# Rebalancing the quantised conv and dense pipeline: level rounding on ScalarE, bias add on VectorE, residual add on GpSimd, a reordered weight prologue and a split last tile

A Trainium2 kernel in raw Bass, reviewed for correctness before it was run.

## The reference

~~~python
import numpy as np
import jax
import jax.numpy as jnp
def _softmax(x, axis=-1):
    return jax.nn.softmax(x, axis=axis)
def _gelu(x):
    return jax.nn.gelu(x, approximate=True)
def _silu(x):
    return jax.nn.silu(x)
def _sigmoid(x):
    return jax.nn.sigmoid(x)
def _layernorm(x, axis=-1, eps=1e-05):
    m = jnp.mean(x, axis=axis, keepdims=True)
    v = jnp.var(x, axis=axis, keepdims=True)
    return (x - m) / jnp.sqrt(v + eps)
def _scatter_add(tgt, idx, src, axis=0):
    return tgt.at[idx].add(src)
def _segment_sum(src, seg, n):
    return jax.ops.segment_sum(src, seg, n)
kernel_name = 'mk_adaln_ffn_d1_seqx_r4_39654d'
def setup_inputs(seed: int=0):
    np.random.seed(seed)
    _w = jnp.asarray
    def _rec_inputs():
        import jax
        import jax.numpy as jnp
        _rk = jax.random.key(seed)
        x = -0.000125 + 0.9999 * jax.random.normal(jax.random.fold_in(_rk, 1), (64, 64, 1024), jnp.float32)
        _lenS = 64 - jax.random.randint(jax.random.fold_in(_rk, 7), (64,), 0, max(1, 64 // 4) + 1, jnp.int32)
        _lenS2 = 64 - jax.random.randint(jax.random.fold_in(_rk, 8), (64,), 0, max(1, 64 // 4) + 1, jnp.int32)
        cond_128 = 0.0061147 + 1.02565 * jax.random.normal(jax.random.fold_in(_rk, 11), (64, 128), jnp.float32)
        fside_S_0 = -0.022604 + 0.987366 * jax.random.normal(jax.random.fold_in(_rk, 12), (64,), jnp.float32)
        return (x, cond_128, fside_S_0)
    x, cond_128, fside_S_0 = _rec_inputs()
    def _L0_cond_setup():
        import jax, jax.numpy as jnp
        import numpy as np
        from jax import lax
        N, C_IN, L = (32, 64, 1024)
        C_OUT, K, GROUPS = (64, 9, 4)
        C_DIM, PAD, STRIDE = (128, 4, 1)
        key = jax.random.key(seed)
        k1, k2, k3, k4, k5 = jax.random.split(key, 5)
        x = jax.random.normal(k1, (N, C_IN, L), dtype=jnp.float32)
        c = jax.random.normal(k2, (N, C_DIM), dtype=jnp.float32)
        weight = jax.random.normal(k3, (C_OUT, C_IN // GROUPS, K), dtype=jnp.float32)
        c_weight = jax.random.normal(k4, (C_OUT, C_DIM), dtype=jnp.float32)
        bias = jax.random.normal(k5, (C_OUT,), dtype=jnp.float32)
        return {'x': x, 'c': c, 'weight': weight, 'c_weight': c_weight, 'bias': bias}
    _L0_cond_all = _L0_cond_setup()
    _L0_cond_in = {k: v for k, v in _L0_cond_all.items() if k in ('weight', 'c_weight')}
    del _L0_cond_all
    def _L0_ffn_setup():
        import jax, jax.numpy as jnp
        import numpy as np
        def _fake_quant(x, bits, axis):
            bound = float(2 ** (bits - 1) - 1)
            absmax = jax.lax.stop_gradient(jnp.max(jnp.abs(x), axis=axis, keepdims=True))
            scale = absmax / bound
            scale = jnp.where(scale == 0.0, jnp.ones_like(scale), scale)
            s = x / scale
            clipped = jnp.clip(s, -bound, bound)
            rounded = clipped + jax.lax.stop_gradient(jnp.round(clipped) - clipped)
            return rounded * scale
        key = jax.random.key(seed)
        k1, k2, k3 = jax.random.split(key, 3)
        B, S, D, F = (4, 512, 1024, 1024)
        x = jax.random.normal(k1, (B, S, D), dtype=jnp.float32)
        kernel = jax.random.normal(k2, (D, F), dtype=jnp.float32) / np.sqrt(D)
        bias = jax.random.normal(k3, (F,), dtype=jnp.float32) * 0.01
        return {'x': x, 'kernel': kernel, 'bias': bias}
    _L0_ffn_all = _L0_ffn_setup()
    _L0_ffn_in = {k: v for k, v in _L0_ffn_all.items() if k in ('kernel', 'bias')}
    del _L0_ffn_all
    return {'x': x, 'cond_128': cond_128, 'fside_S_0': fside_S_0, 'L0_cond_weight': _L0_cond_in['weight'], 'L0_cond_c_weight': _L0_cond_in['c_weight'], 'L0_ffn_kernel': _L0_ffn_in['kernel'], 'L0_ffn_bias': _L0_ffn_in['bias']}
def reference(x, cond_128, fside_S_0, L0_cond_weight, L0_cond_c_weight, L0_ffn_kernel, L0_ffn_bias):
    import jax
    import jax.numpy as jnp
    def _L0_cond_ref(x, c, weight, c_weight, bias):
        import jax, jax.numpy as jnp
        import numpy as np
        from jax import lax
        N, C_IN, L = (32, 64, 1024)
        C_OUT, K, GROUPS = (64, 9, 4)
        C_DIM, PAD, STRIDE = (128, 4, 1)
        out = lax.conv_general_dilated(x, weight, window_strides=(STRIDE,), padding=[(PAD, PAD)], dimension_numbers=('NCH', 'OIH', 'NCH'), feature_group_count=GROUPS)
        ctx = jnp.einsum('nd,od->no', c, c_weight)
        out = out + ctx[:, :, None] + bias[None, :, None]
        return out
    def _L0_ffn_ref(x, kernel, bias):
        import jax, jax.numpy as jnp
        import numpy as np
        def _fake_quant(x, bits, axis):
            bound = float(2 ** (bits - 1) - 1)
            absmax = jax.lax.stop_gradient(jnp.max(jnp.abs(x), axis=axis, keepdims=True))
            scale = absmax / bound
            scale = jnp.where(scale == 0.0, jnp.ones_like(scale), scale)
            s = x / scale
            clipped = jnp.clip(s, -bound, bound)
            rounded = clipped + jax.lax.stop_gradient(jnp.round(clipped) - clipped)
            return rounded * scale
        xq = _fake_quant(x, bits=8, axis=-1)
        kq = _fake_quant(kernel, bits=8, axis=0)
        y = jnp.einsum('bsd,df->bsf', xq, kq)
        bq16 = _fake_quant(bias, bits=16, axis=-1)
        y = y + bq16[None, None, :]
        out = _fake_quant(y, bits=8, axis=-1)
        return out
    x = x + _L0_ffn_ref(_L0_cond_ref(x, cond_128, L0_cond_weight, L0_cond_c_weight, fside_S_0), L0_ffn_kernel, L0_ffn_bias)
    return x
_drawn_inputs = setup_inputs
def setup_inputs(seed=0):
    import zlib
    import numpy as np
    out = dict(_drawn_inputs(seed))
    spreads = {}
    factors = {'L0_ffn_bias': 52.705}
    for name, (base, spread) in spreads.items():
        noise = np.random.default_rng([zlib.crc32(name.encode()), seed]).standard_normal(out[name].shape)
        drawn = base * np.exp(spread * noise) if base else spread * noise
        out[name] = jnp.asarray(drawn.astype(out[name].dtype))
    for name, factor in factors.items():
        out[name] = (out[name] * factor).astype(out[name].dtype)
    return out
~~~

## The kernel before

This version passed the check below.

~~~python
from contextlib import ExitStack
import concourse.bass as bass
from concourse import mybir
ALU = mybir.AluOpType
ACT = mybir.ActivationFunctionType
F32 = mybir.dt.float32
F32R = mybir.dt.float32r
BF16 = mybir.dt.bfloat16
I16 = mybir.dt.int16
AX_X = mybir.AxisListType.X
P = 128
N, C, L = 64, 64, 1024
GROUPS, TAPS, C_DIM = 4, 9, 128
CG = C // GROUPS
Q = P // CG
BLOCKS = L // Q
WIN = BLOCKS + 1
PAD = TAPS // 2
NS = P // CG
TILES = N // NS * GROUPS
F = 1024
HALF = 512
NH = HALF // BLOCKS
JH = HALF // P
TINY = 2.0 ** -126
LAG = (2, 4)
TAIL = LAG[1] + 1
XWIN, XSPLIT, LEVELS, YRING, ORING, RSRING = 4, 3, 6, 5, 4, 8
KB = F // P
K_INT = 4
ACT_K = (1, 3, 5, 7)
def build(nc, xw, xr, wt, cond_t, cw_t, cond_bias, ker, bias, out):
    with ExitStack() as ctx:
        def sb(name, shape, dt):
            return ctx.enter_context(nc.sbuf_tensor(name, shape, dt))
        def ps(name, shape, dt=F32):
            return ctx.enter_context(nc.psum_tensor(name, shape, dt))
        def sem(name):
            return ctx.enter_context(nc.semaphore(name))
        ident = sb("ident", [P, P], F32)
        ident_b = sb("ident_b", [P, P], BF16)
        ones = sb("ones", [P, P], F32)
        mask = sb("mask", [P, NS], F32)
        same = sb("same", [P, CG], F32)
        same_b = sb("same_b", [P, Q, CG], F32)
        warm = sb("warm", [P, 2], F32)
        select = sb("select", [P, N], F32R)
        w_raw = sb("w_raw", [P, 2, Q, GROUPS, CG], F32)
        w_hi = sb("w_hi", [P, 2, GROUPS, Q, CG], F32R)
        w_lo = sb("w_lo", [P, 2, GROUPS, Q, CG], F32R)
        condt = sb("condt", [C_DIM, N], F32)
        cond2 = sb("cond2", [C_DIM, 2, N], F32)
        cwt = sb("cwt", [C_DIM, C], F32)
        cbias = sb("cbias", [1, C], F32)
        ctx_r = sb("ctx_r", [P, C], F32R)
        ctx2 = sb("ctx2", [P, GROUPS, Q, CG], F32R)
        k_raw = sb("k_raw", [P, KB, Q * P], F32)
        k_max = sb("k_max", [P, KB], F32)
        k_scale = sb("k_scale", [P, KB], F32)
        k_inv = sb("k_inv", [P, KB], F32)
        k_int = sb("k_int", [P, K_INT, Q * P], I16)
        k_scale_b = sb("k_scale_b", [P, F], F32)
        kq = sb("kq", [P, Q, F], BF16)
        b_row = sb("b_row", [P, F], F32)
        b_stat = sb("b_stat", [P, 4], F32)
        b_int = sb("b_int", [P, F], I16)
        bq = sb("bq", [P, F], F32)
        xwin = sb("xwin", [P, XWIN, NS * WIN], F32)
        x_hi = sb("x_hi", [P, XSPLIT, NS, WIN], F32R)
        x_lo = sb("x_lo", [P, XSPLIT, NS, WIN], F32R)
        col_max = sb("col_max", [P, 2, NS, Q], F32)
        scale8 = sb("scale8", [P, 2, NS], F32)
        inv8 = sb("inv8", [P, 2, NS], F32)
        picked = sb("picked", [P, 2, NS], F32)
        row_scale = sb("row_scale", [P, RSRING], F32)
        a_int = sb("a_int", [P, 2, NS * BLOCKS], I16)
        a_t = sb("a_t", [P, LEVELS, Q, NS, CG], BF16)
        y = sb("y", [P, YRING, F], F32)
        y_max = sb("y_max", [P, 2], F32)
        y_scale = sb("y_scale", [P, 2], F32)
        y_inv = sb("y_inv", [P, 2], F32)
        y_int = sb("y_int", [P, 2, F], I16)
        o_sb = sb("o_sb", [P, ORING, F], F32)
        conv_ps = ps("conv_ps", [P, 2, 2, HALF])
        dense_ps = ps("dense_ps", [P, 2, HALF])
        small_ps = ps("small_ps", [P, HALF])
        spread_ps = small_ps[:, 0:NS * Q]
        cmax_ps = small_ps[:, NS * Q:NS * Q + NS]
        rmax_ps = small_ps[:, NS * Q + NS:NS * Q + 2 * NS]
        turn_ps = ps("turn_ps", [P, NS, P], I16)
        s = {name: sem(name) for name in (
            "cond_in", "b_in", "ones_made", "ident_made", "ident_b_made", "warm_made",
            "mask_made", "same_made", "same_b_made", "select_made", "cond_made", "ctx_mm",
            "ctx_rounded", "ctx_made", "w_hi_made", "w_lo_made",
            "k_max_made", "k_scale_made", "k_inv_made", "k_rounded_dve", "k_rounded_act",
            "k_turned", "k_taken", "b_max_made", "b_scale_made", "b_inv_made",
            "b_rounded", "b_made",
            "hi_made", "lo_made", "conv_made", "col_max_made", "col_max_masked",
            "max_spread", "row_max_made", "scale_made", "picked_made", "inv_made", "a_rounded", "a_turned",
            "a_made", "dense_made0", "dense_made1", "scaled0", "scaled1", "biased0", "biased1",
            "y_max_made", "y_scale_made", "y_inv_made", "y_rounded", "y_dequantised")}
        w_in = [sem(f"w_in{i}") for i in range(2)]
        xwin_in = [sem(f"xwin_in{i}") for i in range(XWIN)]
        k_in = [sem(f"k_in{i}") for i in range(KB // 2)]
        summed = [sem(f"summed{i}") for i in range(ORING)]
        stored = [sem(f"stored{i}") for i in range(ORING)]
        block = ctx.enter_context(nc.Block())
        def wait(eng, name, value):
            if value > 0:
                eng.wait_ge(s[name] if isinstance(name, str) else name, value)
        def there(t):
            return 0 <= t < TILES
        def half(h):
            return slice(h * HALF, (h + 1) * HALF)
        def nth(t, ring):
            return 16 * (t // ring + 1)
        def k_bank(user):
            return dense_ps[:, user % 2, :]
        K_USERS = (0, 1, 2, 3, "scale0", 4, 5, 6, 7, "scale1")
        def k_taken_of(what):
            return K_USERS.index(what) + 1 if what in K_USERS else 0
        @block.sync
        def _(sp):
            def load_k(pair):
                sp.dma_start(k_raw[:, 2 * pair:2 * pair + 2, :],
                             ker[2 * pair:2 * pair + 2].rearrange("f p d -> p f d")
                             ).then_inc(k_in[pair], 16)
            def load_xwin(t):
                wait(sp, "lo_made", t - XWIN + 1)
                sp.dma_start(xwin[:, t % XWIN, :], xw[t]).then_inc(xwin_in[t % XWIN], 16)
            for ch in range(2):
                sp.dma_start(w_raw[:, ch].rearrange("p q g o -> p (q g o)"), wt[ch]
                             ).then_inc(w_in[ch], 16)
            load_xwin(0)
            load_k(0)
            load_k(1)
            load_xwin(1)
            load_k(2)
            load_k(3)
            load_xwin(2)
            sp.dma_start(b_row[:], bias.partition_broadcast(P)).then_inc(s["b_in"], 16)
            load_xwin(3)
            for k in range(1, TILES + TAIL + 1):
                if XWIN <= k + XWIN - 1 < TILES:
                    load_xwin(k + XWIN - 1)
                t = k - TAIL
                if there(t):
                    at = t % ORING
                    sp.wait_ge(summed[at], nth(t, ORING))
                    sp.dma_start(out[t], o_sb[:, at, :]).then_inc(stored[at], 16)
            for at in range(ORING):
                sp.wait_ge(stored[at], 16 * (TILES // ORING))
        @block.gpsimd
        def _(pool):
            pool.memset(ones[:], 1.0).then_inc(s["ones_made"], 1)
            pool.wait_ge(s["ones_made"], 1)
            pool.affine_select(out=ident[:], in_=ones[:], compare_op=ALU.is_equal, fill=0.0,
                               base=0, pattern=[[-1, P]], channel_multiplier=1
                               ).then_inc(s["ident_made"], 1)
            def split_w(ch):
                pool.wait_ge(s["w_hi_made"], ch + 1)
                pool.tensor_tensor(w_lo[:, ch], w_raw[:, ch].rearrange("p q g o -> p g q o"),
                                   w_hi[:, ch].bitcast(F32), ALU.subtract
                                   ).then_inc(s["w_lo_made"], 1)
            def split(t):
                wait(pool, "hi_made", t + 1)
                wait(pool, "conv_made", t - XSPLIT + 1)
                at = t % XSPLIT
                pool.tensor_tensor(x_lo[:, at].rearrange("p n b -> p (n b)"),
                                   xwin[:, t % XWIN, :],
                                   x_hi[:, at].bitcast(F32).rearrange("p n b -> p (n b)"),
                                   ALU.subtract).then_inc(s["lo_made"], 1)
            def add_bias(t, h):
                wait(pool, "b_made", 1)
                wait(pool, f"scaled{h}", t + 1)
                at = t % YRING
                pool.tensor_tensor(y[:, at, half(h)], y[:, at, half(h)], bq[:, half(h)],
                                   ALU.add).then_inc(s[f"biased{h}"], 1)
            def add_x(t):
                wait(pool, "y_dequantised", t + 1)
                at = t % ORING
                pool.dma_start(o_sb[:, at, :], xr[t], accum_op=ALU.add).then_inc(summed[at], 16)
            for ch in range(2):
                split_w(ch)
            for t in range(2):
                split(t)
            for k in range(TILES + TAIL + 1):
                if there(k + 2):
                    split(k + 2)
                for h in range(2):
                    if there(k - LAG[h]):
                        add_bias(k - LAG[h], h)
                if there(k - TAIL):
                    add_x(k - TAIL)
        @block.scalar
        def _(act):
            act.dma_start(condt[:], cond_t).then_inc(s["cond_in"], 16)
            act.dma_start(cwt[:], cw_t).then_inc(s["cond_in"], 16)
            act.dma_start(cbias[:], cond_bias.unsqueeze(0)).then_inc(s["cond_in"], 16)
            act.wait_ge(s["ones_made"], 1)
            act.activation(warm[:], ones[:, 0:2], ACT.Copy, scale=ones[:, 2:3]
                           ).then_inc(s["warm_made"], 1)
            act.wait_ge(s["ident_made"], 1)
            act.copy(ident_b[:], ident[:]).then_inc(s["ident_b_made"], 1)
            for part in range(2):
                rows = slice(part * N, (part + 1) * N)
                act.copy(select[rows, :], ident[rows, rows]).then_inc(s["select_made"], 1)
            act.wait_ge(s["cond_in"], 48)
            act.copy(cond2[:], condt[:].unsqueeze(1).to_broadcast([C_DIM, 2, N])
                     ).then_inc(s["cond_made"], 1)
            for ch in range(2):
                act.wait_ge(w_in[ch], 16)
                act.copy(w_hi[:, ch], w_raw[:, ch].rearrange("p q g o -> p g q o")
                         ).then_inc(s["w_hi_made"], 1)
            def round_x(t):
                wait(act, xwin_in[t % XWIN], nth(t, XWIN))
                wait(act, "conv_made", t - XSPLIT + 1)
                wait(act, "lo_made", t - XSPLIT + 1)
                act.copy(x_hi[:, t % XSPLIT].rearrange("p n b -> p (n b)"),
                         xwin[:, t % XWIN, :]).then_inc(s["hi_made"], 1)
            def k_round(fb):
                act.wait_ge(s["k_inv_made"], fb // 2 + 1)
                wait(act, "k_taken", k_taken_of(fb - K_INT))
                act.activation(k_int[:, fb % K_INT], k_raw[:, fb, :], ACT.Copy,
                               scale=k_inv[:, fb:fb + 1]).then_inc(s["k_rounded_act"], 1)
            def k_take(user):
                act.wait_ge(s["k_turned"], user + 1)
                what = K_USERS[user]
                if what in ("scale0", "scale1"):
                    ins = act.copy(k_scale_b[:, half(int(what[-1]))], k_bank(user))
                else:
                    ins = act.copy(kq[:, :, what * P:(what + 1) * P],
                                   k_bank(user).bitcast(I16).rearrange("b (q f) -> b q f", q=Q))
                ins.then_inc(s["k_taken"], 1)
            def bias_levels():
                act.wait_ge(s["b_inv_made"], 1)
                act.activation(b_int[:], b_row[:], ACT.Copy, scale=b_stat[:, 2:3]
                               ).then_inc(s["b_rounded"], 1)
                act.wait_ge(s["b_rounded"], 1)
                act.activation(bq[:], b_int[:], ACT.Copy, scale=b_stat[:, 1:2]
                               ).then_inc(s["b_made"], 1)
            def take_levels(t):
                wait(act, "a_turned", t + 1)
                wait(act, "dense_made0", t - LEVELS + 1)
                wait(act, "dense_made1", t - LEVELS + 1)
                act.copy(a_t[:, t % LEVELS].rearrange("b q j o -> b j q o"),
                         turn_ps[:].rearrange("b j (q o) -> b j q o", q=Q)
                         ).then_inc(s["a_made"], 1)
            def quantise(t):
                at, o_at = t % 2, t % ORING
                wait(act, "y_inv_made", t + 1)
                wait(act, "y_dequantised", t - 1)
                act.activation(y_int[:, at], y[:, t % YRING, :], ACT.Copy,
                               scale=y_inv[:, at:at + 1]).then_inc(s["y_rounded"], 1)
                if t >= ORING:
                    act.wait_ge(stored[o_at], nth(t - ORING, ORING))
                wait(act, "y_rounded", t + 1)
                act.activation(o_sb[:, o_at, :], y_int[:, at], ACT.Copy,
                               scale=y_scale[:, at:at + 1]).then_inc(s["y_dequantised"], 1)
            round_x(0)
            k_round(1)
            k_take(0)
            k_take(1)
            round_x(1)
            k_round(3)
            k_take(2)
            k_take(3)
            k_take(4)
            for k in range(TILES + TAIL):
                if there(k - 1):
                    take_levels(k - 1)
                if there(k + 2):
                    round_x(k + 2)
                if k < 2:
                    k_round(5 + 2 * k)
                    k_take(5 + 2 * k)
                    k_take(6 + 2 * k)
                if k == 2:
                    k_take(9)
                if k == 2:
                    bias_levels()
                if there(k - TAIL):
                    quantise(k - TAIL)
        @block.tensor
        def _(pe):
            pe.wait_ge(s["cond_made"], 1)
            pe.matmul(small_ps[:, 0:C], cond2[:].rearrange("d p n -> d (p n)"), cwt[:],
                      start=True, stop=False)
            pe.matmul(small_ps[:, 0:C], ones[0:1, :], cbias[:], start=False, stop=True
                      ).then_inc(s["ctx_mm"], 1)
            def conv(t):
                at, g, n0 = t % 2, t % GROUPS, t // GROUPS * NS
                x_at = t % XSPLIT
                wait(pe, "a_rounded", t - 1)
                wait(pe, "hi_made", t + 1)
                for hs in range(2):
                    ns = slice(n0 + hs * NH, n0 + (hs + 1) * NH)
                    mm = pe.matmul(
                        conv_ps[:, at, hs, :].rearrange("p (n b) -> p n b", n=NH),
                        ctx2[:, g].rearrange("k q o -> k (q o)"),
                        select[:, ns].unsqueeze(2).to_broadcast([P, NH, BLOCKS]),
                        start=True, stop=False, skip_group_check=True)
                for x, w in ((x_hi, w_hi), (x_hi, w_lo), (x_lo, w_hi)):
                    if x is x_lo:
                        wait(pe, "lo_made", t + 1)
                    for ch in range(2):
                        for hs in range(2):
                            mm = pe.matmul(
                                conv_ps[:, at, hs, :].rearrange("p (n b) -> p n b", n=NH),
                                w[:, ch, g].rearrange("p q o -> p (q o)"),
                                x[:, x_at, hs * NH:(hs + 1) * NH, ch:ch + BLOCKS],
                                start=False, stop=False, skip_group_check=True)
                mm.then_inc(s["conv_made"], 1)
            def spread_max(t):
                wait(pe, "col_max_masked", t + 1)
                if t == 0:
                    pe.wait_ge(s["same_b_made"], 1)
                pe.matmul(spread_ps, same_b[:].rearrange("p q o -> p (q o)"),
                          col_max[:, t % 2].rearrange("p n q -> p (n q)"),
                          start=True, stop=True).then_inc(s["max_spread"], 1)
            def turn_levels(t):
                wait(pe, "a_rounded", t + 1)
                wait(pe, "a_made", t)
                for j in range(NS):
                    mm = pe.transpose(turn_ps[:, j, :].bitcast(BF16),
                                      a_int[:, t % 2, j * BLOCKS:(j + 1) * BLOCKS].bitcast(BF16),
                                      ident_b[:])
                mm.then_inc(s["a_turned"], 1)
            def dense(t, h):
                wait(pe, "a_made", t + 1)
                wait(pe, f"scaled{h}", t)
                if t == 0:
                    pe.wait_ge(s["k_taken"], len(K_USERS) - 1 + h)
                for q in range(Q):
                    mm = pe.matmul(dense_ps[:, h, :],
                                   a_t[:, t % LEVELS, q].rearrange("b j o -> b (j o)"),
                                   kq[:, q, half(h)], start=(q == 0), stop=(q == Q - 1))
                mm.then_inc(s[f"dense_made{h}"], 1)
            def k_turn(user):
                wait(pe, "k_taken", user - 1)
                what = K_USERS[user]
                if what in ("scale0", "scale1"):
                    h = int(what[-1])
                    pe.wait_ge(s["k_inv_made"], 2 * (h + 1))
                    for j in range(JH):
                        f = h * JH + j
                        mm = pe.matmul(k_bank(user)[:, j * P:(j + 1) * P],
                                       k_scale[:, f:f + 1].to_broadcast([P, P]), ident[:],
                                       start=True, stop=True)
                else:
                    if what in ACT_K:
                        pe.wait_ge(s["k_rounded_act"], ACT_K.index(what) + 1)
                    else:
                        pe.wait_ge(s["k_rounded_dve"], what // 2 + 1)
                    for q in range(Q):
                        mm = pe.transpose(
                            k_bank(user).bitcast(BF16)[:, q * P:(q + 1) * P],
                            k_int[:, what % K_INT, q * P:(q + 1) * P].bitcast(BF16), ident_b[:])
                mm.then_inc(s["k_turned"], 1)
            pe.wait_ge(s["ident_b_made"], 1)
            pe.wait_ge(s["w_lo_made"], 2)
            pe.wait_ge(s["select_made"], 2)
            pe.wait_ge(s["ctx_made"], 2)
            for k in range(TILES + LAG[1]):
                if there(k):
                    conv(k)
                if k == 0:
                    for user in range(4):
                        k_turn(user)
                if k == 1:
                    for user in range(4, 7):
                        k_turn(user)
                if there(k - 1):
                    turn_levels(k - 1)
                if k == 2:
                    k_turn(9)
                if there(k - LAG[0]):
                    dense(k - LAG[0], 0)
                if there(k):
                    spread_max(k)
                if k == 1:
                    for user in range(7, 9):
                        k_turn(user)
                if there(k - LAG[1]):
                    dense(k - LAG[1], 1)
        @block.vector
        def _(dve):
            dve.wait_ge(s["ident_made"], 1)
            dve.tensor_reduce(mask[:], ident[:].rearrange("p (q o) -> p q o", q=Q), AX_X, ALU.add
                              ).then_inc(s["mask_made"], 1)
            dve.tensor_reduce(same[:], ident[:].rearrange("p (q o) -> p o q", q=Q), AX_X, ALU.add
                              ).then_inc(s["same_made"], 1)
            dve.wait_ge(s["same_made"], 1)
            dve.tensor_copy(same_b[:], same[:].unsqueeze(1).to_broadcast([P, Q, CG])
                            ).then_inc(s["same_b_made"], 1)
            dve.wait_ge(s["ctx_mm"], 1)
            dve.tensor_copy(ctx_r[:], small_ps[:, 0:C]).then_inc(s["ctx_rounded"], 1)
            dve.wait_ge(s["ctx_rounded"], 1)
            dve.tensor_copy(ctx2[0:N], ctx_r[0:N].bitcast(F32).rearrange("k (g o) -> k g o", g=GROUPS)
                            .unsqueeze(2).to_broadcast([N, GROUPS, Q, CG])
                            ).then_inc(s["ctx_made"], 1)
            dve.tensor_tensor(
                ctx2[N:P],
                small_ps[N:P, 0:C].rearrange("k (g o) -> k g o", g=GROUPS)
                .unsqueeze(2).to_broadcast([N, GROUPS, Q, CG]),
                ctx_r[N:P].bitcast(F32).rearrange("k (g o) -> k g o", g=GROUPS)
                .unsqueeze(2).to_broadcast([N, GROUPS, Q, CG]), ALU.subtract
                ).then_inc(s["ctx_made"], 1)
            def k_levels(pair):
                fs = slice(2 * pair, 2 * pair + 2)
                dve.wait_ge(k_in[pair], 16)
                dve.tensor_reduce(k_max[:, fs], k_raw[:, fs, :], AX_X, ALU.max,
                                  apply_absolute_value=True).then_inc(s["k_max_made"], 1)
                dve.wait_ge(s["k_max_made"], pair + 1)
                dve.tensor_scalar(k_scale[:, fs], k_max[:, fs], 1.0 / 127, TINY, ALU.mult,
                                  ALU.max).then_inc(s["k_scale_made"], 1)
                dve.wait_ge(s["k_scale_made"], pair + 1)
                dve.reciprocal(k_inv[:, fs], k_scale[:, fs]).then_inc(s["k_inv_made"], 1)
                dve.wait_ge(s["k_inv_made"], pair + 1)
                fb = 2 * pair
                wait(dve, "k_taken", k_taken_of(fb - K_INT))
                dve.tensor_scalar(k_int[:, fb % K_INT], k_raw[:, fb, :], k_inv[:, fb:fb + 1], None,
                                  ALU.mult).then_inc(s["k_rounded_dve"], 1)
            def bias_scale():
                dve.wait_ge(s["b_in"], 16)
                dve.tensor_reduce(b_stat[:, 0:1], b_row[:], AX_X, ALU.max,
                                  apply_absolute_value=True).then_inc(s["b_max_made"], 1)
                dve.wait_ge(s["b_max_made"], 1)
                dve.tensor_scalar(b_stat[:, 1:2], b_stat[:, 0:1], 1.0 / 32767, TINY, ALU.mult,
                                  ALU.max).then_inc(s["b_scale_made"], 1)
                dve.wait_ge(s["b_scale_made"], 1)
                dve.reciprocal(b_stat[:, 2:3], b_stat[:, 1:2]).then_inc(s["b_inv_made"], 1)
            def scale_half(t, h):
                wait(dve, f"dense_made{h}", t + 1)
                wait(dve, "y_rounded", t - YRING + 1)
                dve.scalar_tensor_tensor(out=y[:, t % YRING, half(h)], in0=dense_ps[:, h, :],
                                         scalar=row_scale[:, t % RSRING:t % RSRING + 1],
                                         in1=k_scale_b[:, half(h)],
                                         op0=ALU.mult, op1=ALU.mult).then_inc(s[f"scaled{h}"], 1)
            def column_max(t):
                wait(dve, "conv_made", t + 1)
                dve.tensor_reduce(cmax_ps,
                                  conv_ps[:, t % 2].rearrange("p h (n b) -> p (h n) b", b=BLOCKS),
                                  AX_X, ALU.max, apply_absolute_value=True
                                  ).then_inc(s["col_max_made"], 1)
                wait(dve, "col_max_made", t + 1)
                wait(dve, "max_spread", t - 1)
                if t == 0:
                    dve.wait_ge(s["mask_made"], 1)
                dve.tensor_tensor(col_max[:, t % 2], cmax_ps.unsqueeze(2).to_broadcast([P, NS, Q]),
                                  mask[:].unsqueeze(1).to_broadcast([P, NS, Q]), ALU.mult
                                  ).then_inc(s["col_max_masked"], 1)
            def levels(t):
                at, r_at = t % 2, t % RSRING
                wait(dve, "max_spread", t + 1)
                dve.tensor_reduce(rmax_ps, spread_ps.rearrange("p (n q) -> p n q", q=Q),
                                  AX_X, ALU.max).then_inc(s["row_max_made"], 1)
                wait(dve, "row_max_made", t + 1)
                dve.tensor_scalar(scale8[:, at], rmax_ps, 1.0 / 127, TINY, ALU.mult,
                                  ALU.max).then_inc(s["scale_made"], 1)
                wait(dve, "scaled1", t - RSRING + 1)
                dve.tensor_tensor_reduce(out=picked[:, at], in0=rmax_ps, in1=mask[:],
                                         scale=1.0 / 127, scalar=0.0, op0=ALU.mult, op1=ALU.add,
                                         accum_out=row_scale[:, r_at:r_at + 1]
                                         ).then_inc(s["picked_made"], 1)
                wait(dve, "scale_made", t + 1)
                dve.reciprocal(inv8[:, at], scale8[:, at]).then_inc(s["inv_made"], 1)
                wait(dve, "inv_made", t + 1)
                wait(dve, "a_turned", t - 1)
                dve.tensor_tensor(a_int[:, at].rearrange("p (n b) -> p n b", b=BLOCKS),
                                  conv_ps[:, at].rearrange("p h (n b) -> p (h n) b", b=BLOCKS),
                                  inv8[:, at].unsqueeze(2).to_broadcast([P, NS, BLOCKS]), ALU.mult
                                  ).then_inc(s["a_rounded"], 1)
            def out_scale(t):
                at = slice(t % 2, t % 2 + 1)
                wait(dve, "biased0", t + 1)
                wait(dve, "biased1", t + 1)
                dve.tensor_reduce(y_max[:, at], y[:, t % YRING, :], AX_X, ALU.max,
                                  apply_absolute_value=True).then_inc(s["y_max_made"], 1)
                wait(dve, "y_max_made", t + 1)
                wait(dve, "y_dequantised", t - 1)
                dve.tensor_scalar(y_scale[:, at], y_max[:, at], 1.0 / 127, TINY, ALU.mult,
                                  ALU.max).then_inc(s["y_scale_made"], 1)
                wait(dve, "y_scale_made", t + 1)
                dve.reciprocal(y_inv[:, at], y_scale[:, at]).then_inc(s["y_inv_made"], 1)
            k_levels(0)
            k_levels(1)
            for k in range(TILES + TAIL):
                if there(k):
                    column_max(k)
                if k < 2:
                    k_levels(2 + k)
                if there(k - TAIL):
                    out_scale(k - TAIL)
                if there(k - LAG[0]):
                    scale_half(k - LAG[0], 0)
                if there(k):
                    levels(k)
                if there(k - LAG[1]):
                    scale_half(k - LAG[1], 1)
                if k == 1:
                    bias_scale()
def kernel(x, cond_128, fside_S_0, L0_cond_weight, L0_cond_c_weight, L0_ffn_kernel, L0_ffn_bias):
    import numpy as np
    import concourse.bacc as bacc
    from concourse.bass_utils import run_bass_kernel_spmd
    x = np.asarray(x).reshape(N // NS, NS, GROUPS, CG, L)
    padded = np.pad(x, ((0, 0),) * 4 + ((PAD, PAD),))
    windows = padded.reshape(N // NS, NS, GROUPS, CG, WIN, Q)[..., ::-1].transpose(0, 2, 5, 3, 1, 4)
    taps = np.asarray(L0_cond_weight).reshape(GROUPS, CG, CG, TAPS)[..., ::-1].transpose(2, 3, 0, 1)
    taps = np.pad(taps.reshape(CG, TAPS, C), ((0, 0), (Q - 1, Q - 1), (0, 0)))
    toeplitz = np.stack([np.stack([taps[:, Q * (1 - ch) + u:Q * (1 - ch) + u + Q]
                                   for u in range(Q)]) for ch in range(2)])
    turned = np.asarray(L0_ffn_kernel).reshape(P, Q, KB, P).transpose(2, 3, 1, 0)
    arrays = {
        "x_windows": windows.reshape(TILES, P, NS * WIN),
        "x_rows": x.transpose(0, 2, 1, 3, 4).reshape(TILES, P, L),
        "taps": toeplitz.reshape(2, P, Q * C),
        "cond_t": np.asarray(cond_128).T,
        "c_weight_t": np.asarray(L0_cond_c_weight).T,
        "cond_bias": np.asarray(fside_S_0),
        "ffn_kernel": turned.reshape(KB, P, Q * P),
        "ffn_bias": np.asarray(L0_ffn_bias),
    }
    arrays = {k: np.ascontiguousarray(v) for k, v in arrays.items()}
    nc = bacc.Bacc("TRN2", target_bir_lowering=False, num_devices=1)
    args = [nc.dram_tensor(k, v.shape, mybir.dt.from_np(v.dtype), kind="ExternalInput").ap()
            for k, v in arrays.items()]
    out = nc.dram_tensor("out", (TILES, P, F), F32, kind="ExternalOutput").ap()
    build(nc, *args, out)
    got = run_bass_kernel_spmd(nc, [arrays], core_ids=[0]).results[0]["out"]
    return np.ascontiguousarray(got.reshape(N // NS, GROUPS, NS, CG, F).transpose(0, 2, 1, 3, 4)
                                ).reshape(N, C, F)
~~~

## The change

The change spreads the steady-state work more evenly. ScalarE now rounds the convolution levels, VectorE scales the dense result in place in PSUM and adds the bias, and GpSimd adds the residual from SBUF instead of through an accumulating DMA. Rows of `x` are prefetched into a five-deep `o_sb` ring, and the result is added over them before the store. Dense half 0 may start as soon as its half of the kernel is ready, while the other weight blocks go through PSUM bank 1. Warm-up matmuls keep TensorE busy early, and the last tile is finished and stored in two halves.

~~~diff
--- before.py
+++ after.py
@@ -24,12 +24,15 @@
 JH = HALF // P
 TINY = 2.0 ** -126
 LAG = (2, 4)
 TAIL = LAG[1] + 1
-XWIN, XSPLIT, LEVELS, YRING, ORING, RSRING = 4, 3, 6, 5, 4, 8
+XWIN, XSPLIT, LEVELS, YRING, ORING, RSRING = 4, 3, 6, 5, 5, 8
 KB = F // P
 K_INT = 4
-ACT_K = (1, 3, 5, 7)
+ACT_K = (1, 3)
+DVE_K = (0, 2, 4, 5, 6, 7)
+WARM = 2
+LAST = TILES - 1
 def build(nc, xw, xr, wt, cond_t, cw_t, cond_bias, ker, bias, out):
     with ExitStack() as ctx:
         def sb(name, shape, dt):
             return ctx.enter_context(nc.sbuf_tensor(name, shape, dt))
@@ -97,14 +100,16 @@
             "b_rounded", "b_made",
             "hi_made", "lo_made", "conv_made", "col_max_made", "col_max_masked",
             "max_spread", "row_max_made", "scale_made", "picked_made", "inv_made", "a_rounded", "a_turned",
             "a_made", "dense_made0", "dense_made1", "scaled0", "scaled1", "biased0", "biased1",
-            "y_max_made", "y_scale_made", "y_inv_made", "y_rounded", "y_dequantised")}
+            "y_max_made", "y_scale_made", "y_inv_made", "y_rounded", "y_dequantised", "o_made", "last_rounded", "last_made")}
         w_in = [sem(f"w_in{i}") for i in range(2)]
         xwin_in = [sem(f"xwin_in{i}") for i in range(XWIN)]
         k_in = [sem(f"k_in{i}") for i in range(KB // 2)]
-        summed = [sem(f"summed{i}") for i in range(ORING)]
+        x_in = [sem(f"x_in{i}") for i in range(ORING)]
         stored = [sem(f"stored{i}") for i in range(ORING)]
+        def conv_cols(at):
+            return conv_ps[:, at].rearrange("p h (n b) -> p (h n) b", b=BLOCKS)
         block = ctx.enter_context(nc.Block())
         def wait(eng, name, value):
             if value > 0:
                 eng.wait_ge(s[name] if isinstance(name, str) else name, value)
@@ -114,9 +119,9 @@
             return slice(h * HALF, (h + 1) * HALF)
         def nth(t, ring):
             return 16 * (t // ring + 1)
         def k_bank(user):
-            return dense_ps[:, user % 2, :]
+            return dense_ps[:, user % 2 if user < 5 else 1, :]
         K_USERS = (0, 1, 2, 3, "scale0", 4, 5, 6, 7, "scale1")
         def k_taken_of(what):
             return K_USERS.index(what) + 1 if what in K_USERS else 0
         @block.sync
@@ -139,18 +144,32 @@
             load_k(3)
             load_xwin(2)
             sp.dma_start(b_row[:], bias.partition_broadcast(P)).then_inc(s["b_in"], 16)
             load_xwin(3)
+            def load_x(t):
+                at = t % ORING
+                if t >= ORING:
+                    sp.wait_ge(stored[at], nth(t - ORING, ORING))
+                sp.dma_start(o_sb[:, at, :], xr[t]).then_inc(x_in[at], 16)
+            def store(t):
+                sp.wait_ge(s["o_made"], t + 1)
+                sp.dma_start(out[t], o_sb[:, t % ORING, :]).then_inc(stored[t % ORING], 16)
+            def store_last():
+                for h in range(2):
+                    sp.wait_ge(s["last_made"], h + 1)
+                    sp.dma_start(out[LAST][:, half(h)], o_sb[:, LAST % ORING, half(h)]
+                                 ).then_inc(stored[LAST % ORING], 16)
             for k in range(1, TILES + TAIL + 1):
                 if XWIN <= k + XWIN - 1 < TILES:
                     load_xwin(k + XWIN - 1)
-                t = k - TAIL
-                if there(t):
-                    at = t % ORING
-                    sp.wait_ge(summed[at], nth(t, ORING))
-                    sp.dma_start(out[t], o_sb[:, at, :]).then_inc(stored[at], 16)
+                if there(k - TAIL + 2):
+                    load_x(k - TAIL + 2)
+                if 0 <= k - TAIL - 1 < LAST:
+                    store(k - TAIL - 1)
+            store_last()
             for at in range(ORING):
-                sp.wait_ge(stored[at], 16 * (TILES // ORING))
+                sp.wait_ge(stored[at], nth(LAST - (LAST - at) % ORING, ORING)
+                           + 16 * (at == LAST % ORING))
         @block.gpsimd
         def _(pool):
             pool.memset(ones[:], 1.0).then_inc(s["ones_made"], 1)
             pool.wait_ge(s["ones_made"], 1)
@@ -169,29 +188,22 @@
                 pool.tensor_tensor(x_lo[:, at].rearrange("p n b -> p (n b)"),
                                    xwin[:, t % XWIN, :],
                                    x_hi[:, at].bitcast(F32).rearrange("p n b -> p (n b)"),
                                    ALU.subtract).then_inc(s["lo_made"], 1)
-            def add_bias(t, h):
-                wait(pool, "b_made", 1)
-                wait(pool, f"scaled{h}", t + 1)
-                at = t % YRING
-                pool.tensor_tensor(y[:, at, half(h)], y[:, at, half(h)], bq[:, half(h)],
-                                   ALU.add).then_inc(s[f"biased{h}"], 1)
             def add_x(t):
+                at = t % ORING
                 wait(pool, "y_dequantised", t + 1)
-                at = t % ORING
-                pool.dma_start(o_sb[:, at, :], xr[t], accum_op=ALU.add).then_inc(summed[at], 16)
+                pool.wait_ge(x_in[at], nth(t, ORING))
+                pool.tensor_tensor(o_sb[:, at, :], y[:, t % YRING, :], o_sb[:, at, :], ALU.add
+                                   ).then_inc(s["o_made"], 1)
             for ch in range(2):
                 split_w(ch)
             for t in range(2):
                 split(t)
-            for k in range(TILES + TAIL + 1):
+            for k in range(TILES + TAIL):
                 if there(k + 2):
                     split(k + 2)
-                for h in range(2):
-                    if there(k - LAG[h]):
-                        add_bias(k - LAG[h], h)
-                if there(k - TAIL):
+                if 0 <= k - TAIL < LAST:
                     add_x(k - TAIL)
         @block.scalar
         def _(act):
             act.dma_start(condt[:], cond_t).then_inc(s["cond_in"], 16)
@@ -219,9 +231,8 @@
                 act.copy(x_hi[:, t % XSPLIT].rearrange("p n b -> p (n b)"),
                          xwin[:, t % XWIN, :]).then_inc(s["hi_made"], 1)
             def k_round(fb):
                 act.wait_ge(s["k_inv_made"], fb // 2 + 1)
-                wait(act, "k_taken", k_taken_of(fb - K_INT))
                 act.activation(k_int[:, fb % K_INT], k_raw[:, fb, :], ACT.Copy,
                                scale=k_inv[:, fb:fb + 1]).then_inc(s["k_rounded_act"], 1)
             def k_take(user):
                 act.wait_ge(s["k_turned"], user + 1)
@@ -245,50 +256,81 @@
                 wait(act, "dense_made1", t - LEVELS + 1)
                 act.copy(a_t[:, t % LEVELS].rearrange("b q j o -> b j q o"),
                          turn_ps[:].rearrange("b j (q o) -> b j q o", q=Q)
                          ).then_inc(s["a_made"], 1)
+            def round_levels(t):
+                at = t % 2
+                wait(act, "inv_made", t + 1)
+                wait(act, "a_turned", t - 1)
+                for n in range(NS):
+                    ins = act.activation(a_int[:, at, n * BLOCKS:(n + 1) * BLOCKS],
+                                         conv_cols(at)[:, n, :], ACT.Copy,
+                                         scale=inv8[:, at, n:n + 1])
+                ins.then_inc(s["a_rounded"], 1)
             def quantise(t):
-                at, o_at = t % 2, t % ORING
                 wait(act, "y_inv_made", t + 1)
                 wait(act, "y_dequantised", t - 1)
-                act.activation(y_int[:, at], y[:, t % YRING, :], ACT.Copy,
-                               scale=y_inv[:, at:at + 1]).then_inc(s["y_rounded"], 1)
-                if t >= ORING:
-                    act.wait_ge(stored[o_at], nth(t - ORING, ORING))
+                act.activation(y_int[:, t % 2], y[:, t % YRING, :], ACT.Copy,
+                               scale=y_inv[:, t % 2:t % 2 + 1]).then_inc(s["y_rounded"], 1)
                 wait(act, "y_rounded", t + 1)
-                act.activation(o_sb[:, o_at, :], y_int[:, at], ACT.Copy,
-                               scale=y_scale[:, at:at + 1]).then_inc(s["y_dequantised"], 1)
+                act.activation(y[:, t % YRING, :], y_int[:, t % 2], ACT.Copy,
+                               scale=y_scale[:, t % 2:t % 2 + 1]).then_inc(s["y_dequantised"], 1)
+            def quantise_last():
+                at = LAST % 2
+                wait(act, "y_inv_made", LAST + 1)
+                wait(act, "y_dequantised", LAST - 1)
+                for h in range(2):
+                    act.activation(y_int[:, at, half(h)], y[:, LAST % YRING, half(h)], ACT.Copy,
+                                   scale=y_inv[:, at:at + 1]).then_inc(s["last_rounded"], 1)
             round_x(0)
             k_round(1)
             k_take(0)
             k_take(1)
             round_x(1)
-            k_round(3)
-            k_take(2)
-            k_take(3)
-            k_take(4)
-            for k in range(TILES + TAIL):
-                if there(k - 1):
-                    take_levels(k - 1)
-                if there(k + 2):
-                    round_x(k + 2)
-                if k < 2:
-                    k_round(5 + 2 * k)
-                    k_take(5 + 2 * k)
-                    k_take(6 + 2 * k)
+            for k in range(TILES + TAIL - 1):
                 if k == 2:
-                    k_take(9)
-                if k == 2:
+                    take_levels(1)
+                    k_take(5)
+                    k_take(6)
+                    round_x(4)
                     bias_levels()
+                elif k == 3:
+                    k_take(7)
+                    k_take(8)
+                    take_levels(2)
+                    round_x(5)
+                else:
+                    if k == 4:
+                        k_take(9)
+                    if there(k - 1):
+                        take_levels(k - 1)
+                    if there(k + 2):
+                        round_x(k + 2)
+                if k == 0:
+                    k_round(3)
+                    k_take(2)
+                    k_take(3)
+                    k_take(4)
                 if there(k - TAIL):
                     quantise(k - TAIL)
+                if there(k):
+                    round_levels(k)
+            quantise_last()
         @block.tensor
         def _(pe):
+            def warm_up():
+                for i in range(WARM):
+                    pe.matmul(dense_ps[:, 1, :].rearrange("p (i f) -> p i f", f=P), ident[:],
+                              ident[:].unsqueeze(1).to_broadcast([P, JH, P]),
+                              start=True, stop=True)
+            pe.wait_ge(s["ident_made"], 1)
+            warm_up()
             pe.wait_ge(s["cond_made"], 1)
             pe.matmul(small_ps[:, 0:C], cond2[:].rearrange("d p n -> d (p n)"), cwt[:],
                       start=True, stop=False)
             pe.matmul(small_ps[:, 0:C], ones[0:1, :], cbias[:], start=False, stop=True
                       ).then_inc(s["ctx_mm"], 1)
+            warm_up()
             def conv(t):
                 at, g, n0 = t % 2, t % GROUPS, t // GROUPS * NS
                 x_at = t % XSPLIT
                 wait(pe, "a_rounded", t - 1)
@@ -327,18 +369,18 @@
                                       ident_b[:])
                 mm.then_inc(s["a_turned"], 1)
             def dense(t, h):
                 wait(pe, "a_made", t + 1)
-                wait(pe, f"scaled{h}", t)
+                wait(pe, f"biased{h}", t)
                 if t == 0:
-                    pe.wait_ge(s["k_taken"], len(K_USERS) - 1 + h)
+                    pe.wait_ge(s["k_taken"], k_taken_of(f"scale{h}"))
                 for q in range(Q):
                     mm = pe.matmul(dense_ps[:, h, :],
                                    a_t[:, t % LEVELS, q].rearrange("b j o -> b (j o)"),
                                    kq[:, q, half(h)], start=(q == 0), stop=(q == Q - 1))
                 mm.then_inc(s[f"dense_made{h}"], 1)
             def k_turn(user):
-                wait(pe, "k_taken", user - 1)
+                wait(pe, "k_taken", user if user > 5 else user - 1)
                 what = K_USERS[user]
                 if what in ("scale0", "scale1"):
                     h = int(what[-1])
                     pe.wait_ge(s["k_inv_made"], 2 * (h + 1))
@@ -350,9 +392,9 @@
                 else:
                     if what in ACT_K:
                         pe.wait_ge(s["k_rounded_act"], ACT_K.index(what) + 1)
                     else:
-                        pe.wait_ge(s["k_rounded_dve"], what // 2 + 1)
+                        pe.wait_ge(s["k_rounded_dve"], DVE_K.index(what) + 1)
                     for q in range(Q):
                         mm = pe.transpose(
                             k_bank(user).bitcast(BF16)[:, q * P:(q + 1) * P],
                             k_int[:, what % K_INT, q * P:(q + 1) * P].bitcast(BF16), ident_b[:])
@@ -360,30 +402,43 @@
             pe.wait_ge(s["ident_b_made"], 1)
             pe.wait_ge(s["w_lo_made"], 2)
             pe.wait_ge(s["select_made"], 2)
             pe.wait_ge(s["ctx_made"], 2)
+            def k_turns(first, last):
+                for user in range(first, last + 1):
+                    k_turn(user)
             for k in range(TILES + LAG[1]):
+                if k == 4:
+                    k_turn(9)
                 if there(k):
                     conv(k)
                 if k == 0:
-                    for user in range(4):
-                        k_turn(user)
+                    k_turns(0, 1)
                 if k == 1:
-                    for user in range(4, 7):
-                        k_turn(user)
-                if there(k - 1):
+                    k_turns(2, 4)
+                if k == 3:
+                    k_turns(7, 8)
+                if k in (2, 3, TILES):
+                    dense(k - LAG[0], 0)
+                    if k == TILES:
+                        dense(k - LAG[1], 1)
                     turn_levels(k - 1)
-                if k == 2:
-                    k_turn(9)
-                if there(k - LAG[0]):
-                    dense(k - LAG[0], 0)
-                if there(k):
+                    if k == 2:
+                        k_turns(5, 6)
+                    if there(k):
+                        spread_max(k)
+                elif k == 1:
                     spread_max(k)
-                if k == 1:
-                    for user in range(7, 9):
-                        k_turn(user)
-                if there(k - LAG[1]):
-                    dense(k - LAG[1], 1)
+                    turn_levels(k - 1)
+                else:
+                    if there(k - 1):
+                        turn_levels(k - 1)
+                    if there(k - LAG[0]):
+                        dense(k - LAG[0], 0)
+                    if there(k):
+                        spread_max(k)
+                    if there(k - LAG[1]):
+                        dense(k - LAG[1], 1)
         @block.vector
         def _(dve):
             dve.wait_ge(s["ident_made"], 1)
             dve.tensor_reduce(mask[:], ident[:].rearrange("p (q o) -> p q o", q=Q), AX_X, ALU.add
@@ -416,12 +471,14 @@
                                   ALU.max).then_inc(s["k_scale_made"], 1)
                 dve.wait_ge(s["k_scale_made"], pair + 1)
                 dve.reciprocal(k_inv[:, fs], k_scale[:, fs]).then_inc(s["k_inv_made"], 1)
                 dve.wait_ge(s["k_inv_made"], pair + 1)
-                fb = 2 * pair
-                wait(dve, "k_taken", k_taken_of(fb - K_INT))
-                dve.tensor_scalar(k_int[:, fb % K_INT], k_raw[:, fb, :], k_inv[:, fb:fb + 1], None,
-                                  ALU.mult).then_inc(s["k_rounded_dve"], 1)
+                for fb in (2 * pair, 2 * pair + 1):
+                    if fb in DVE_K:
+                        wait(dve, "k_taken", k_taken_of(fb - K_INT))
+                        dve.tensor_scalar(k_int[:, fb % K_INT], k_raw[:, fb, :],
+                                          k_inv[:, fb:fb + 1], None, ALU.mult
+                                          ).then_inc(s["k_rounded_dve"], 1)
             def bias_scale():
                 dve.wait_ge(s["b_in"], 16)
                 dve.tensor_reduce(b_stat[:, 0:1], b_row[:], AX_X, ALU.max,
                                   apply_absolute_value=True).then_inc(s["b_max_made"], 1)
@@ -431,13 +488,18 @@
                 dve.wait_ge(s["b_scale_made"], 1)
                 dve.reciprocal(b_stat[:, 2:3], b_stat[:, 1:2]).then_inc(s["b_inv_made"], 1)
             def scale_half(t, h):
                 wait(dve, f"dense_made{h}", t + 1)
-                wait(dve, "y_rounded", t - YRING + 1)
-                dve.scalar_tensor_tensor(out=y[:, t % YRING, half(h)], in0=dense_ps[:, h, :],
+                dve.scalar_tensor_tensor(out=dense_ps[:, h, :], in0=dense_ps[:, h, :],
                                          scalar=row_scale[:, t % RSRING:t % RSRING + 1],
                                          in1=k_scale_b[:, half(h)],
                                          op0=ALU.mult, op1=ALU.mult).then_inc(s[f"scaled{h}"], 1)
+            def add_bias(t, h):
+                wait(dve, f"scaled{h}", t + 1)
+                wait(dve, "b_made", 1)
+                wait(dve, "o_made", t - YRING + 1)
+                dve.tensor_tensor(y[:, t % YRING, half(h)], dense_ps[:, h, :], bq[:, half(h)],
+                                  ALU.add).then_inc(s[f"biased{h}"], 1)
             def column_max(t):
                 wait(dve, "conv_made", t + 1)
                 dve.tensor_reduce(cmax_ps,
                                   conv_ps[:, t % 2].rearrange("p h (n b) -> p (h n) b", b=BLOCKS),
@@ -464,14 +526,8 @@
                                          accum_out=row_scale[:, r_at:r_at + 1]
                                          ).then_inc(s["picked_made"], 1)
                 wait(dve, "scale_made", t + 1)
                 dve.reciprocal(inv8[:, at], scale8[:, at]).then_inc(s["inv_made"], 1)
-                wait(dve, "inv_made", t + 1)
-                wait(dve, "a_turned", t - 1)
-                dve.tensor_tensor(a_int[:, at].rearrange("p (n b) -> p n b", b=BLOCKS),
-                                  conv_ps[:, at].rearrange("p h (n b) -> p (h n) b", b=BLOCKS),
-                                  inv8[:, at].unsqueeze(2).to_broadcast([P, NS, BLOCKS]), ALU.mult
-                                  ).then_inc(s["a_rounded"], 1)
             def out_scale(t):
                 at = slice(t % 2, t % 2 + 1)
                 wait(dve, "biased0", t + 1)
                 wait(dve, "biased1", t + 1)
@@ -482,25 +538,38 @@
                 dve.tensor_scalar(y_scale[:, at], y_max[:, at], 1.0 / 127, TINY, ALU.mult,
                                   ALU.max).then_inc(s["y_scale_made"], 1)
                 wait(dve, "y_scale_made", t + 1)
                 dve.reciprocal(y_inv[:, at], y_scale[:, at]).then_inc(s["y_inv_made"], 1)
+            def add_x_last():
+                at, o_at = LAST % 2, LAST % ORING
+                dve.wait_ge(x_in[o_at], nth(LAST, ORING))
+                for h in range(2):
+                    dve.wait_ge(s["last_rounded"], h + 1)
+                    dve.scalar_tensor_tensor(out=o_sb[:, o_at, half(h)], in0=y_int[:, at, half(h)],
+                                             scalar=y_scale[:, at:at + 1],
+                                             in1=o_sb[:, o_at, half(h)],
+                                             op0=ALU.mult, op1=ALU.add
+                                             ).then_inc(s["last_made"], 1)
             k_levels(0)
-            k_levels(1)
             for k in range(TILES + TAIL):
                 if there(k):
                     column_max(k)
-                if k < 2:
-                    k_levels(2 + k)
+                if k < 3:
+                    k_levels(1 + k)
                 if there(k - TAIL):
                     out_scale(k - TAIL)
                 if there(k - LAG[0]):
                     scale_half(k - LAG[0], 0)
                 if there(k):
                     levels(k)
+                if k == 1:
+                    bias_scale()
+                if there(k - LAG[0]):
+                    add_bias(k - LAG[0], 0)
                 if there(k - LAG[1]):
                     scale_half(k - LAG[1], 1)
-                if k == 1:
-                    bias_scale()
+                    add_bias(k - LAG[1], 1)
+            add_x_last()
 def kernel(x, cond_128, fside_S_0, L0_cond_weight, L0_cond_c_weight, L0_ffn_kernel, L0_ffn_bias):
     import numpy as np
     import concourse.bacc as bacc
     from concourse.bass_utils import run_bass_kernel_spmd
~~~

## The check

The check is the build for the chip, then a run in the instruction-level simulator with its race detector on. The run must end, and the outputs must be finite and agree with the reference within bounds. The ways it can end:

A. it passes
B. a data race: two accesses to the same memory (SBUF, PSUM or DRAM) that nothing orders, a PSUM bank conflict among them
C. a semaphore race: a wait that different increments can meet, or an increment or clear that is not ordered with a wait and can change what the wait sees
D. deadlock or hang: instructions wait on each other for ever, whether the build finds the cycle, the simulator stops, or the run times out
E. NaN or inf turns up in an output or on the way
F. wrong values: finite, but they differ from the reference by more than the check allows
G. a read of memory that was never written or still holds another tile's data, or an access out of bounds
H. the build refuses the kernel: no space, an operand or instruction that the hardware rules do not allow, or a check of the builder such as low-precision accumulation
I. the chip stops the program with an error

## The review, before the run

**Weight prologue (bank reuse and deadlock), the riskiest area.** Users 0, 2 and 4 use bank 0; users 1, 3 and 5 to 9 use bank 1.
- `wait(pe, "k_taken", user if user > 5 else user - 1)` makes user 5 wait for 4 takes (user 3 gone). Users 6 to 9 each wait for the user before them.
- `dense(0,0)` waits for 5 takes. That frees bank 0 and covers `kq` columns 0:512 and scale half 0. `dense(0,1)` waits for 10.
- `k_int` reuse: blocks 4, 5, 6, 7 wait for 1, 2, 3, 4 takes. `DVE_K.index(what) + 1` gives 1 to 6 in production order.
- PE order is turns 0-1 at k=0, 2-4 at k=1, 5-6 at k=2, 7-8 at k=3, and 9 at the head of k=4. ScalarE takes them in the same order.
- At k=2, PE runs `turn_levels(1)` before turns 5-6, and ScalarE runs `take_levels(1)` before takes 5-6. VectorE's `add_bias(0,0)` waits for `b_made`, which ScalarE reaches after take 6 and `round_x(4)`. Neither needs that add. No cycle.

**conv_ps, inv8, a_int.** `conv(t)` waits for `a_rounded` t-1, so ScalarE has finished reading slot t-2. One increment follows eight activations and relies on in-order completion within an engine. The passing version already relied on that for `row_scale`, since nothing waits on `picked_made`. `inv8` is rewritten at t+2 only after `conv_made` t+3, which follows that `a_rounded`. `a_int` is guarded by `a_turned`. The two conv slots are separate bank pairs, and `column_max(t)` ends before `inv_made`.

**dense_ps.** VectorE scales in place, waits on `scaled{h}`, then adds the bias. PE now waits on `biased{h}`. The scale and the bias add each take one PSUM tensor input.

**y ring.** ScalarE dequantises into `y` after `y_rounded`, and GpSimd reads it after `y_dequantised`. `add_bias(t)` waits for `o_made` t-4, which is `add_x(t-5)` for five slots.

**o_sb and DMA counts.** `load_x(t)` comes at SP trip t+3 and waits for `store(t-5)`, issued at trip t+1. `store(t)` comes at trip t+6. Tile 31 uses slot 1: six whole stores give 96, two halves make 128, and the final wait is 112+16=128. Slot 0 ends at 112, slots 2 to 4 at 96. `x_in[1]` reaches 112 for tile 31. The two half stores share a semaphore, but only their full total is waited for.

**Tail.** ScalarE's loop reaches `quantise(30)` at k=35, then `quantise_last`. PE at k=32 runs `dense(30,0)`, `dense(28,1)`, `turn_levels(31)`; every operand comes from trip 31 or earlier. VectorE reaches `out_scale(31)` at k=36. GpSimd stops at tile 30. Rewriting `y_int[1]` and `y_scale[1]` needs 30 dequantised tiles, and both wait for that.

**small_ps.** PE still writes `spread_ps` only between `col_max_masked` and VectorE's `max_spread` wait.

**Space and operands.** SBUF sums to about 193,300 bytes per partition, under the roughly 208 KiB the Trainium skill's SBUF page calls usable. PSUM still has eight banks. The warm-up writes 512 fp32 columns to bank 1, and later PE transposes overwrite them. `add_x_last` mixes an int16 `in0` with an fp32 `in1`; VectorE computes in fp32, so this should be legal and exact.

**Numerics.** The same products are rounded to int16. ScalarE already rounded kernel and output levels this way, and the residual is still added after dequantisation.

**Least trusted place.** While `dense(1,0)` reads `kq[:, q, half(0)]`, ScalarE may still write `kq[:, :, what * P:(what + 1) * P]` for block 7. Columns 512 and above are disjoint from 0:512, but the write is strided over all q, so its bounding range covers the read. Only a coarse detector would object. The two half-row stores to `out[LAST]` interleave in DRAM likewise.

Chances: A 83%, B 6%, C 1%, D 3%, E 1%, F 2%, G 1%, H 3%, I 0%.

Forecast: A

## The result

The version passed the check. It also gave the right result on a Trainium2 chip.

## An earlier try

An earlier version of this change deadlocked:

~~~text
DeadlockException: Deadlock detected!
simulate(): machine quiescent with 30 timeline(s) still parked — deadlock:
  core 0 I-1325: parked on DeviceAcquire { device: Engine { engine: PE, component: WAIT_STAGE }, role: OTHER, parts: DeviceParts { mask: 65535, mode: 0 } }
  core 0 I-1325: parked on SemWait { wait: SyncWait { sync_type: semaphore, id: 122, ant_name: Some("k_taken"), wait_mode: sem_ge_imm, wait_value: Some(9), wait_reg: None }, receive_overhead_ns: 29 }
  core 0 I-1326: parked on DeviceAcquire { device: Engine { engine: PE, component: WAIT_STAGE }, role: OTHER, parts: DeviceParts { mask: 65535, mode: 0 } }
  core 0 I-1327: parked on DeviceAcquire { device: Engine { engine: PE, component: WAIT_STAGE }, role: OTHER, parts: DeviceParts { mask: 65535, mode: 0 } }
  core 0 I-1328: parked on DeviceAcquire { device: Engine { engine: PE, component: WAIT_STAGE }, role: OTHER, parts: DeviceParts { mask: 65535, mode: 0 } }
  core 0 I-1329: parked on DeviceAcquire { device: Engine { engine: PE, component: WAIT_STAGE }, role: OTHER, parts: DeviceParts { mask: 65535, mode: 0 } }
[cut]
~~~

From that version to this one:

~~~diff
--- before.py
+++ after.py
@@ -372,7 +372,7 @@
                 wait(pe, "a_made", t + 1)
                 wait(pe, f"biased{h}", t)
                 if t == 0:
-                    pe.wait_ge(s["k_taken"], len(K_USERS) - 1 + h)
+                    pe.wait_ge(s["k_taken"], k_taken_of(f"scale{h}"))
                 for q in range(Q):
                     mm = pe.matmul(dense_ps[:, h, :],
                                    a_t[:, t % LEVELS, q].rearrange("b j o -> b (j o)"),
~~~

## Which parts matter

Each of these was run through the same check:

- the change without its part at lines 223 to 291 (from `wait(act, "k_taken", k_taken_of(fb - K_INT))`) of the kernel before: failed with a data race ("RaceCondition: Single-core race (core 0) / WRITE(k_int) without proper synchronization with prior op WRITE(k_int) which is Activation instruction #21, but this WRITE is only synchronized with Activation instructions through #15. / Prior Instruction I-483 : ACT Activation wait:S[k_taken]>=2 out=[dt.int16@k_int_set+1024:[[4096, 128], [1, 1024]]] in=[dt.float32@k_raw_set+5120:[[8192, 128], [1, 1024]], 0, dt.float32@k_inv_set+5:[[8, 128], [1, 1]], 0] func=ActivationFunctionType.Copy  update:S[k_rounded_act]++1")

## Why

**Weight prologue against the dense start.** Turns 5 to 9 now go through bank 1 (`user % 2 if user < 5 else 1`), so bank 0 is free after user 4. `dense(0, 0)` waits for `k_taken_of("scale0")`, which is 5. By then `kq` columns 0:512 and scale half 0 are in place.

The earlier try decides how tight this is. In PE's program, trip k=2 has `dense(k - LAG[0], 0)` ahead of `k_turns(5, 6)`. Turns 7-8 stand in trip 3 and turn 9 in trip 4. The earlier wait was `len(K_USERS) - 1 + h`, which is 9 for h=0. Only turns 0 to 4 precede it, so at most five takes can happen. ScalarE's trip 2 starts with `take_levels(1)`, which needs the `turn_levels(1)` that PE has after that dense. Its `k_take(5)`, next in line, needs `k_turned` 6, from a turn that PE has not reached either. So PE waited on ScalarE, and ScalarE waited on a later instruction of PE. The log shows PE parked on `k_taken` with `wait_value: Some(9)`. `k_turn(9)` also waits for 9, but it stands later, and the one-line repair touches only the dense wait. That old value was sound in the kernel before, where all ten turns precede the first dense.

**Mirrored order on PE and ScalarE.** At k=2 PE runs `turn_levels(1)` and then turns 5-6; ScalarE runs `take_levels(1)` and then takes 5-6. At k=3 both put the weight blocks first. Swapping only one side can close a cycle. With PE's side alone swapped at k=2, turn 6 waits for take 5, which would stand behind `take_levels(1)`, which would wait for a `turn_levels(1)` placed after turn 6 (not run).

**Bank 1 reuse.** `wait(pe, "k_taken", user if user > 5 else user - 1)` makes users 6 to 9 wait for the take just before them. Keeping `user - 1` throughout would let turn 6 overwrite what ScalarE still reads for user 5 (not run).

**`k_int` ownership.** VectorE now rounds blocks 5 and 7, and ScalarE keeps only 1 and 3. VectorE waits for `k_taken_of(fb - K_INT)`, so block 1 has been taken before block 5 replaces it in slot 1. ScalarE's dropped wait was zero for blocks 1 and 3 anyway.

The run without the ScalarE part shows the two sides must move together. Its prior operation reads `k_raw` at 5120 and `k_inv` at 5 and writes `k_int` at 1024. That is block 5 in slot 1, from the old `k_round(5 + 2 * k)`. The unordered write is not named in the report. By the code it is VectorE's own write of block 5, since both pass `k_taken` 2 and neither waits for the other.

**In-place dense result.** VectorE scales into `dense_ps`, waits on `scaled{h}` and adds the bias. PE waits on `biased{h}`. Leaving the old `scaled{h}` wait would free the bank while the bias add still reads it (not run).

**Rings.** `add_bias` waits for `o_made` t-4, which means `add_x(t-5)` has read the five-deep `y` slot. `load_x` waits for the store of t-5. The last tile makes slot 1 reach 96+32=128, matching the final wait of 112+16.

**What is not settled.** No run takes the mirrored order, the `biased` wait or the ring waits away one by one. The run with a part left out kept much of ScalarE's old code and stopped at the first race, so it says nothing about `round_levels`.

## On a chip

Two points to ask of a chip run are PSUM bank collisions under real timing and ScalarE's conversion to int16. The Trainium skill's PSUM page says the chip does not arbitrate when two engines meet in one bank and quadrant, but raises an error and can return wrong data. One right result on a Trainium2 chip was reported, which answers for that run; nothing shown tells how other timings would fall.

## The review in hindsight

The forecast was right. The deciding step was working out the prologue with numbers: "`dense(0,0)` waits for 5 takes", set beside "PE order is turns 0-1 at k=0, 2-4 at k=1, 5-6 at k=2, 7-8 at k=3, and 9 at the head of k=4". That comparison is exactly the one on which the earlier try failed with 9 in place of 5.

The `k_int` counts (1, 2, 3, 4 takes) likewise covered the buffer in which the run with a part left out raced.

One gap is real. The order of `turn_levels` and `take_levels` against the weight blocks was spelled out only for k=2. For k=3 the review says merely that ScalarE takes them "in the same order". The code closes it: PE has `k_turns(7, 8)` before `turn_levels(k - 1)`, and ScalarE has `k_take(7)`, `k_take(8)` before `take_levels(2)`.

The doubt over `kq` was left to the detector. The columns are disjoint, and the run showed no complaint.

## What to carry to other kernels

When instructions are reordered on one engine, recount every semaphore value it waits for against the increments that its earlier instructions make possible. A value that was safe behind ten producers can wait on the engine's own later work when only five stand ahead of it. When work on a shared ring moves from one engine to another, check that the old owner's writes go in the same change, because both owners can pass the same wait and race.
